# A change to a kernel

A Trainium2 kernel in raw Bass. Each change is traced through the code before it is run; then its result is given, and at the end why.

## The inputs

From the reference program:

~~~python
kernel_name = 'mk_conv_preact_d4_conv_nchw1024_r2_3c9fa2'
~~~

The reference program's inputs, by name, type and shape:

~~~text
x: float32 [8, 512, 32, 32]
L0_conv_conv_w: float32 [512, 537]
L0_conv_conv_b: float32 [512]
L1_conv_in_proj_w: float32 [1536, 512]
L1_conv_in_proj_b: float32 [1536]
L1_conv_dw_w: float32 [512, 1, 3]
L1_conv_dw_b: float32 [512]
L1_conv_dbc_w: float32 [34, 512]
L1_conv_dbc_b: float32 [34]
L1_conv_A_log: float32 [2, 8]
L1_conv_Dparam: float32 [2]
L1_conv_mobius: float32 [2, 4]
L1_conv_out_proj_w: float32 [512, 512]
L1_conv_out_proj_b: float32 [512]
L2_conv_weight: float32 [512, 512]
L2_conv_bias: float32 [512, 1]
L3_conv_weight: float32 [512, 512]
L3_conv_bias: float32 [512, 1]
~~~

## The kernel

This version passes the check below. Parts that the changes do not touch are left out, as marked.

~~~python
from contextlib import ExitStack
import numpy as np
import concourse.bass as bass
from concourse import mybir
F32, F16, I32 = mybir.dt.float32, mybir.dt.float16, mybir.dt.int32
ALU, ACT, AX = mybir.AluOpType, mybir.ActivationFunctionType, mybir.AxisListType
P = 128
B, C, H, W = 8, 512, 32, 32
N = H * W
KC = C // P
HALF = 512
NT = N // P
S, HEADS = 8, 2
DH = C // HEADS
J = 1 + 2 * S
ROW = DH + J
# ... lines 17 to 26 left out
def constants():
    v = np.arange(P)
    parts = {}
    parts["ident"] = np.eye(P)
    parts["upto"] = v[:, None] <= v[None, :]
    parts["after"] = v[:, None] > v[None, :]
    same8 = (v[:, None] // T8) == (v[None, :] // T8)
    parts["same8"] = same8
    parts["after8"] = same8 & (v[:, None] > v[None, :])
    parts["group_mean"] = ((v[:, None] // 16) == (v[None, :] // 16)) / 16.0
    parts["ones"] = np.ones((P, P))
    blocks = [(s, size) for size in (128, 64, 32, 16) for s in range(0, P, size)]
    left, right = np.zeros((P, HEADS, G)), np.zeros((P, HEADS, G))
    keep = np.ones((P, HEADS))
    for h in range(HEADS):
        groups = [g for g in range(G) if g != FAR_GROUP[h]]
        for g, (s, size) in zip(groups, blocks):
            left[s:s + size // 2, h, g] = 1
            right[s + size // 2:s + size, h, g] = 1
        left[:, h, FAR_GROUP[h]] = right[:, h, FAR_GROUP[h]] = 1
        keep[FAR_GROUP[h] * S:(FAR_GROUP[h] + 1) * S, h] = 0
    parts["left"], parts["right"] = left, right
    parts["off_left"], parts["off_right"] = BIG * (1 - left), BIG * (1 - right)
    parts["keep"] = keep
    parts["within8"] = (v[:, None] % T8) <= np.arange(T8)[None, :]
    parts["eq8"] = (v[:, None] % T8) == np.arange(T8)[None, :]
    parts["block16"] = (v[:, None] // T8) == np.arange(P // T8)[None, :]
    n = np.arange(N).reshape(NT, P).T
    y, x = n // W, n % W
    inside = np.zeros((P, NT, 5, 5))
    for r in range(5):
        for c in range(5):
            inside[:, :, r, c] = ((y + r - 2 >= 0) & (y + r - 2 < H) & (x + c - 2 >= 0) & (x + c - 2 < W))
    parts["inside"] = inside
# ... lines 61 to 66 stand in the diff
        a = np.asarray(a, np.float32).reshape(P, -1)
        at[name] = (pos, a.shape[1])
        pos += a.shape[1]
        cols.append(a)
    return at, np.concatenate(cols, axis=1)
def build(nc, d):
    at, packed = constants()
    with ExitStack() as ctx:
        def sb(name, shape, dt=F32):
            return ctx.enter_context(nc.sbuf_tensor(name, shape, dt))
        def sem(name):
            return ctx.enter_context(nc.semaphore(name))
        w_hi = {"L0": sb("w0_hi", [P, KC, C], F16), "in": sb("win_hi", [P, KC, 3 * C], F16),
                "L2": sb("w2_hi", [P, KC, C], F16), "L3": sb("w3_hi", [P, KC, C], F16)}
        w_lo = {"L0": sb("w0_lo", [P, KC, C], F16), "in": sb("win_lo", [P, KC, 3 * C], F16),
                "L2": sb("w2_lo", [P, KC, C], F16), "L3": sb("w3_lo", [P, KC, C], F16)}
        w_corr = sb("w_corr", [P, C], F16)
        w_out = sb("w_out", [P, KC, C])
        w_dbc = sb("w_dbc", [P, KC, HEADS * J])
        cst = sb("cst", [P, packed.shape[1]])
        def const(name):
            o, n = at[name]
            return cst[:, o:o + n]
        ident, upto, after, same8, after8 = map(const, ("ident", "upto", "after", "same8", "after8"))
        X = (sb("x_even", [P, KC, N]), sb("x_odd", [P, KC, N]))
        buf_a = sb("buf_a", [P, KC * N])
        buf_b = sb("buf_b", [P, KC * N + 16])
        gate = sb("gate", [P, KC, N])
        res = sb("res", [P, KC, N])
        rows = sb("rows", [P, HEADS * NT * ROW])
        work = sb("work", [P, 2 * N])
        work2 = sb("work2", [P, 7 * DH])
        scan_tmp = sb("scan_tmp", [P, 2 * NT * T8 * S])
        mv = sb("mv", [P, 2, NT, G])
        mv8 = sb("mv8", [P, NT, T8])
        md8 = sb("md8", [P, NT * T8])[:, :]
        gam = sb("gam", [S, HEADS, NT])
        a_col = sb("a_col", [S, HEADS])
        sm = sb("sm", [P, 8, 16])
        bn = [sb(f"bn{g}", [P, KC, 2, 6]) for g in range(4)]
        st = [sb(f"st{g}", [P, KC, 6]) for g in range(4)]
        shift = sb("shift", [P, 2, KC])
        minus_half = sb("minus_half", [P, 1])[:, :]
# ... lines 110 to 115 stand in the diff
        norm_row = sb("norm_row", [NT, P])[:, :]
        zero_pad = sb("zero_pad", [2, REACH])[:, :]
        def pair(t):
            v = t[:, 0:KC * N].bitcast(F16).rearrange("p (a k n) -> p a k n", a=2, k=KC)
            return v[:, 0], v[:, 1]
        a_hi, a_lo = pair(buf_a)
        b_hi, b_lo = pair(buf_b)
        gn_hi_of = (a_hi, a_hi, b_hi, b_hi)
        gn_lo_of = (a_lo, a_lo, b_lo, b_lo)
        conv_in = buf_b[:, 0:KC * (N + 2)].rearrange("p (b n) -> p b n", b=KC)
        conv_out = res[:, 2:4, :]
        yscan = buf_b[:, 0:KC * N].rearrange("p (h c d) -> p h c d", h=HEADS, c=NT)
        rows4 = rows[:, :].rearrange("p (h t r) -> p h t r", h=HEADS, t=NT)
        ytok = [rows[:, h * NT * ROW:h * NT * ROW + NT * DH].rearrange("p (t d) -> p t d", t=NT)
                for h in range(HEADS)]
        gram = rows[:, 0:NT * PITCH].rearrange("p (t w) -> p t w", t=NT)
        near = rows[:, NT * PITCH:NT * (PITCH + 2 * REACH + 1)].rearrange("p (t j) -> p t j", t=NT)
        near_shifts = bass.AP(near.tensor, near.offset, [list(near.ap[0]), [2 * REACH + 1, NT], [W, 5], [1, 5]])
        factors = rows[:, NT * (PITCH + 2 * REACH + 1):NT * (PITCH + 2 * REACH + 1) + 2 * NT * TAPS] \
            .rearrange("p (a t k) -> p a t k", a=2, t=NT)
        corr_tok = work2[:, 3 * HALF:3 * HALF + NT * TAPS].rearrange("p (t k) -> p t k", t=NT)
        arg8 = scan_tmp[:, 0:NT * T8 * S].rearrange("p (a s) -> p a s", s=S)
        mvc = scan_tmp[:, NT * T8 * S:].rearrange("p (c t s) -> p c t s", c=NT, t=T8)
        corr3 = scan_tmp[:, 0:NT * 96].rearrange("p (t a k) -> p t a k", t=NT, a=3)
        def scratch(z):
            v = X[1 - z][:, :, :].rearrange("p k n -> p (k n)")
            return [v[:, a * N:(a + 1) * N] for a in range(4)]
        mmat = work[:, 0:N]
        diag = work[:, N:2 * N]
        normed = work[:, :].rearrange("p (b n) -> p b n", b=2)
        tmp = work2[:, 0:3 * HALF].rearrange("p (b n) -> p b n", b=3)
        diag_room = scan_tmp[:, NT * 96:NT * 96 + 2 * P].rearrange("p (b n) -> p b n", b=2)
        hst = work2[:, :].rearrange("p (c d) -> p c d", c=7)
        bdbc_sb = sb("bdbc_sb", [P, HEADS * J])
        ps = [ctx.enter_context(nc.psum_tensor(f"bank{i}", [P, HALF], F32)) for i in range(8)]
        gn_ps = [ps[7][:, 2 * KC * g:2 * KC * (g + 1)].rearrange("p (k a) -> p k a", k=KC) for g in range(4)]
        norm_ps = ps[7][0:NT, P:2 * P]
        shift_ps = ps[6]
        gram_bank = (1, 2, 5, 6)
        gram_ps = lambda t: ps[gram_bank[t // 2]][:, (t % 2) * WIN:(t % 2 + 1) * WIN]
        tok_banks = ((4, 5), (6, 3))
        yt_bank = ((5, 6), (3, 4), (3, 3), (4, 4))
        dh_bank = lambda c: (5, 6, 0, 5)[c // 2]
        factor_bank = ((3, 5), (5, 3))
        in_bank = (3, 4, 6, 1, 2, 1, 2, 1, 2, 1, 4, 5, 6, 3, 2, 1, 4, 5) + (2, 1) * 3
        out_bank = (0, 1, 2, 5, 6, 0, 3, 4)
        l2_bank = (3, 4, 0, 1, 2, 5, 3, 4)
        l0_bank = (0, 1, 2, 5, 3, 4, 0, 1)
        l3_bank = (2, 5, 3, 4, 0, 1, 2, 5)
# ... lines 165 to 170 stand in the diff
        WI = {"L0": 0, "in": 1, "L2": 2, "L3": 3}
        names = """w_in_L0 w_in_in w_in_L2 w_in_L3 w_hi_L0 w_hi_in w_hi_L2 w_hi_L3 w_lo_L0 w_lo_in w_lo_rest
            w_sc_in w_max w_maxc w_maxt w_maxr w_maxb w_scl w_corrz mob_in par_in rest_in cst_in score_out score_in0 score_in1
            p_abcd p_sqrt p_count p_zero p_score p_rank a_in a_exp x_in x_out early_in
            pad_zero pad_out gram_mm gram_d norm_t norm_max norm_pow norm_row norm_out norm_in norm_m gram_ev gram_pad
            gram_out0 gram_out1 gram_out2 gram_out3 gram_in corr_msk corr_t corr_cp corr_lo
# ... lines 177 to 183 stand in the diff
                   gram_mm=NT, gram_d=NT, norm_t=1, norm_max=2, norm_pow=2, norm_row=1, norm_out=16, norm_in=16, norm_m=2, gram_ev=NT,
                   gram_pad=5, gram_out0=16, gram_out1=16, gram_out2=16, gram_out3=16, gram_in=16 * NT, corr_msk=1, corr_t=2, corr_cp=2, corr_lo=2,
                   l0_done=8, l0_evac=8, l0_add_pool=4, l0_add_dve=4, in_done=24, in_evac=24, out_done=8, out_evac=8, out_add=8,
                   l2_done=8, l2_add=8, l3_done=8, l3_add=8,
                   conv_pad=1, conv_mac=3 * KC, conv_act=KC, tok_mm=KC, tok_ev=KC, dbc_mm=1, sp_z=2,
                   sp_dve=10, sp_act=2, row_ready=1, scattered0=16 * NT, scattered1=16 * NT, scanrows0=16, scanrows1=16,
# ... lines 190 to 196 stand in the diff
                    f"gn_bias{g}": 1, f"gn_hi{g}": KC, f"gn_norm{g}": KC, f"gn_split{g}": KC}
        CMP_STEPS = 3 + 2 * NT - 1 + 1
        SCORES = 5 + 2 * 14
        def wait(eng, name, m, n):
            if n:
                eng.wait_ge(s[name], m * per[name] + n)
        def images(eng, image):
            image(0, 0)
            with eng.Fori(0, (B - 2) // 2) as j:
                image(2 * j + 1, 1)
                image(2 * j + 2, 0)
            image(B - 1, 1, True)
        def l0_added(eng, m, u):
            wait(eng, "l0_add_pool", m, (u + 2) // 2)
            wait(eng, "l0_add_dve", m, (u + 1) // 2)
        def half_of(u):
            o, half = divmod(u, 2)
            return o, slice(half * HALF, (half + 1) * HALF)
        def out_unit_of(u):
            half, o = divmod(u, KC)
            return o, slice(half * HALF, (half + 1) * HALF)
        def in_unit_at(q):
            part, u = divmod(q, 8)
            return (part,) + half_of(u)
# ... lines 221 to 234 left out
        cmp_room = flat(gate)[:, 6 * C:6 * C + N // 2]
        score_col = md8[:, 0:HEADS * NT]
        counts = sm[:, 0:3, :]
        mob = sb("mob", [P, 40])
        rank_sum = sb("rank_sum", [P, HEADS * NT])
        wmax = sb("wmax", [P, 17])
        @block.sync
        def _(eng):
# ... lines 243 to 246 left out
            for k in range(KC):
                eng.dma_start(X[0][:, k, :], d["x"][0, k * P:(k + 1) * P, :]).then_inc(s["x_in"], 16)
# ... lines 249 to 254 left out
            eng.dma_start(bass.AP(d_norm.tensor, d_norm.offset, [[N + REACH, 2], [1, REACH]]), zero_pad).then_inc(s["pad_out"], 16)
# ... lines 256 to 258 left out
            def correlation(m):
                wait(eng, "gram_pad", m, 5)
                def band_in(pair):
                    wait(eng, f"gram_out{pair}", m, 16)
                    for t in (2 * pair, 2 * pair + 1):
                        band = bass.AP(d_gram.tensor, d_gram.offset + t * P * PITCH, [[PITCH + 1, P], [W, 5], [1, 5]])
                        eng.dma_start(corr_tok[:, t, :].rearrange("p (r c) -> p r c", r=5), band).then_inc(s["gram_in"], 16)
                def norms_around():
                    wait(eng, "norm_row", m, 1)
                    eng.dma_start(d_norm[0, REACH:REACH + N].rearrange("(t p) -> t p", t=NT), norm_row).then_inc(s["norm_out"], 16)
                    wait(eng, "norm_out", m, 16)
                    around = bass.AP(d_norm.tensor, d_norm.offset, [[1, P], [P, NT], [1, 2 * REACH + 1]])
                    eng.dma_start(near, around).then_inc(s["norm_in"], 16)
                for pair in range(NT // 2):
                    wait(eng, "gram_ev", m, 2 * pair + 2)
                    eng.dma_start(d_gram[2 * pair:2 * pair + 2].rearrange("t p w -> p t w"),
                                  gram[:, 2 * pair:2 * pair + 2, :]).then_inc(s[f"gram_out{pair}"], 16)
                    if pair:
                        band_in(pair - 1)
                if is_first(m):
                    norms_around()
                    band_in(NT // 2 - 1)
                else:
                    band_in(NT // 2 - 1)
                    norms_around()
            def image(m, z, last=False):
                first = is_first(m)
                def early(k):
                    eng.dma_start(normed[:, k % 2, :], d["x"][bass.ds(m + 1, 1), k * P:(k + 1) * P, :].rearrange("a p n -> (a p) n")).then_inc(s["early_in"], 16)
                if not (first or last):
                    wait(eng, "gn_split1", m, KC)
                    early(0)
                    early(1)
                    wait(eng, "gn_raw0", m + 1, 4)
                    early(2)
                    early(3)
# ... lines 295 to 309 stand in the diff
                    eng.dma_start(d["out"][bass.ds(m, 1), k * P:(k + 1) * P, :].rearrange("a p n -> (a p) n"), X[z][:, k, :]).then_inc(s["x_out"], 16)
            correlation(0)
            eng.wait_ge(s["p_score"], SCORES)
            for h in range(HEADS):
                eng.dma_start(d_score[h], score_col[:, NT * h:NT * h + NT]).then_inc(s["score_out"], 16)
            eng.wait_ge(s["score_out"], 16 * HEADS)
            for h in range(HEADS):
                eng.dma_start(score_rows[h], d_score[h].rearrange("p q -> (p q)").unsqueeze(0).broadcast_to([P, N])).then_inc(s[f"score_in{h}"], 16)
            eng.wait_ge(s["w_lo_L0"], KC + 1)
            weights("L2")
            weights("L3")
            images(eng, image)
            eng.wait_ge(s["x_out"], B * per["x_out"])
        @block.gpsimd
        def _(eng):
            eng.memset(corr_stage, 0.0).then_inc(s["w_corrz"], 1)
            eng.memset(zero_pad, 0.0).then_inc(s["pad_zero"], 1)
            eng.memset(minus_half, -0.5).then_inc(s["half_in"], 1)
            eng.wait_ge(s["half_in"], 1)
            def rstd(m, g):
                wait(eng, f"gn_var{g}", m, 3)
                eng.tensor_tensor(st[g][:, :, 4], st[g][:, :, 3], minus_half.broadcast_to([P, KC]), ALU.pow).then_inc(s[f"gn_rstd{g}"], 1)
            def chunk_rstd(m, g, k):
                wait(eng, f"gn_var{g}", m, 4 * k + 3)
                eng.tensor_tensor(st[g][:, k:k + 1, 4], st[g][:, k:k + 1, 3], minus_half, ALU.pow).then_inc(s[f"gn_rstd{g}"], 1)
            def pads(m):
                eng.memset(gram[:, :, 0:2], 0.0).then_inc(s["gram_pad"], 1)
                eng.memset(gram[:, :, 2 + WIN:PITCH], 0.0).then_inc(s["gram_pad"], 1)
                eng.memset(gram[:, 0, 2:2 + 64], 0.0).then_inc(s["gram_pad"], 1)
                eng.memset(gram[:, NT - 1, 2 + WIN - 64:2 + WIN], 0.0).then_inc(s["gram_pad"], 1)
                eng.memset(corr3[:, :, :, TAPS:], 0.0).then_inc(s["gram_pad"], 1)
            def norms(m):
                for half in range(2):
                    wait(eng, "norm_max", m, half + 1)
                    c = slice(half * NT // 2, (half + 1) * NT // 2)
                    eng.tensor_tensor(square[:, 1, c], square[:, 0, c], minus_half.broadcast_to([P, NT // 2]), ALU.pow).then_inc(s["norm_pow"], 1)
            def l0_add(m, z, u):
                o, c = half_of(u)
                wait(eng, "l0_evac", m, u + 1)
                eng.tensor_tensor(X[z][:, o, c], X[z][:, o, c], tmp[:, u % 3, :], ALU.add).then_inc(s["l0_add_pool"], 1)
# ... lines 350 to 355 stand in the diff
                    eng.wait_ge(s["w_lo_in"], KC)
                else:
                    wait(eng, "l3_done", m - 1, 8)
                eng.nop(nofuse=True)
                eng.memset(conv_in[:, :, 0:N + 2:N + 1], 0.0).then_inc(s["conv_pad"], 1)
                l0_added(eng, m, 7)
                eng.nop(nofuse=True)
                eng.memset(hst, 0.0).then_inc(s["h_zero"], 1)
                wait(eng, "row_ready", m, 1)
                wait(eng, "tok_ev", m, KC)
                eng.nop(nofuse=True)
                for h in range(HEADS):
                    if h and not (first or last):
                        rstd(m + 1, 0)
                    if first:
                        eng.wait_ge(s["p_rank"], h + 1)
                        eng.nop(nofuse=True)
# ... lines 373 to 378 stand in the diff
                    eng.tensor_tensor(diag.rearrange("p (c b t) -> p c b t", c=NT, t=T8),
# ... lines 380 to 396 stand in the diff
                    wait(eng, "yt_mm", m, 2 * KC)
                    eng.nop(nofuse=True)
                    pads(m + 1)
                    rstd(m, 2)
                    norms(m + 1)
                    rstd(m, 3)
                    l0_adds(m + 1, 1 - z)
                    rstd(m + 1, 1)
                else:
                    for g in (2, 3):
                        for k in range(KC):
                            chunk_rstd(m, g, k)
            rstd(0, 0)
            pads(0)
            norms(0)
            def in_low(n):
                k, v = wchunks["in"][n]
                eng.wait_ge(s["w_hi_in"], n + 1)
                eng.tensor_tensor(w_lo["in"][:, k, :], v, w_hi["in"][:, k, :], ALU.subtract).then_inc(s["w_lo_in"], 1)
            in_low(0)
            l0_add(0, 0, 0)
            in_low(1)
            l0_add(0, 0, 2)
            in_low(2)
# ... lines 421 to 426 left out
        def _(eng):
# ... lines 428 to 433 left out
            eng.dma_start(par[:, TAP:TAP + 3 * KC], d["taps"]).then_inc(s["par_in"], 16)
            eng.dma_start(bdbc_sb[:, :], d["bdbc"].broadcast_to([P, HEADS * J])).then_inc(s["par_in"], 16)
            eng.dma_start(mob[:, 24:40], d["alog"].broadcast_to([P, 16])).then_inc(s["a_in"], 16)
            eng.dma_start(par[:, 56:58], d["dpar"].broadcast_to([P, 2])).then_inc(s["a_in"], 16)
            for h in range(HEADS):
                eng.dma_start(a_col[:, h:h + 1], d["alog_col"][h]).then_inc(s["a_in"], 16)
            eng.wait_ge(s["p_abcd"], 3)
            act(mob[:, 20:22], mob[:, 18:20], ACT.Sqrt).then_inc(s["p_sqrt"], 1)
            scale = lambda name: par[:, SCL + WI[name]:SCL + WI[name] + 1]
            def l0_weights():
                eng.wait_ge(s["w_scl"], 4)
                for k, v in wchunks["L0"]:
                    act(w_hi["L0"][:, k, :], v, ACT.Copy, scale=scale("L0")).then_inc(s["w_hi_L0"], 1)
                for t in range(NT):
                    a, z = (64 if t == 0 else 0), (WIN - 64 if t == NT - 1 else WIN)
                    wait(eng, "gram_mm", 0, (t | 1) + 1)
                    act(gram[:, t, 2 + a:2 + z], gram_ps(t)[:, a:z], ACT.Copy).then_inc(s["gram_ev"], 1)
                for r in range(3):
                    act(w_corr[32 * r:32 * r + 32, :], corr_stage[32 * r:32 * r + 32, :], ACT.Copy, scale=par[32 * r:32 * r + 32, SCL:SCL + 1]).then_inc(s["w_hi_L0"], 1)
            def inv(name):
                return par[:, INV + WI[name]:INV + WI[name] + 1]
            def normalize(m, g, k, x, by_chunk=False):
                if k == 0 or by_chunk:
                    wait(eng, f"gn_bias{g}", m, k + 1 if by_chunk else 1)
# ... lines 458 to 465 stand in the diff
                act(normed[:, k % 2, :], x[:, k, :], ACT.Identity, bias=st[g][:, k, 5:6], scale=st[g][:, k, 4:5]).then_inc(s[f"gn_norm{g}"], 1)
            def in_weights(n):
                eng.wait_ge(s["w_scl"], 8)
                k, v = wchunks["in"][n]
                act(v, v, ACT.Copy, scale=scale("in")).then_inc(s["w_sc_in"], 1)
                eng.wait_ge(s["w_sc_in"], n + 1)
                act(w_hi["in"][:, k, :], v, ACT.Copy).then_inc(s["w_hi_in"], 1)
            def rest_weights():
                eng.wait_ge(s["w_scl"], 12)
                for name in ("L2", "L3"):
                    for k, v in wchunks[name]:
                        act(w_hi[name][:, k, :], v, ACT.Copy, scale=scale(name)).then_inc(s["w_hi_" + name], 1)
            def shifts_copy(m, half):
                wait(eng, "corr_t", m, half + 1)
                act(corr[0:96, half * HALF:(half + 1) * HALF], shift_ps[0:96, :], ACT.Copy).then_inc(s["corr_cp"], 1)
            def l0_evac(m, u):
                o, _ = half_of(u)
                wait(eng, "l0_done", m, u + 1)
                if u >= 3:
                    l0_added(eng, m, u - 3)
                act(tmp[:, u % 3, :], ps[l0_bank[u]][:, :], ACT.Relu, bias=par[:, B0 + o:B0 + o + 1], scale=inv("L0")).then_inc(s["l0_evac"], 1)
            def out_evac(m, u):
                o, _ = out_unit_of(u)
                wait(eng, "out_done", m, u + 1)
# ... lines 490 to 492 left out
            def in_evac(m, q):
# ... lines 494 to 501 left out
                if part == 1:
                    wait(eng, "in_evac", m, q + 1)
                    act(dst, dst, ACT.Silu).then_inc(s["silu2"], 1)
# ... lines 505 to 513 left out
            def image(m, z, last=False):
                first = is_first(m)
# ... lines 516 to 521 left out
                def first_tap(k):
                    if first:
# ... lines 524 to 527 left out
                        act(conv_out[:, k % 2, :], conv_in[:, k, 1:N + 1], ACT.Identity, bias=par[:, BCONV + k:BCONV + k + 1],
# ... lines 529 to 553 left out
                if first:
# ... lines 555 to 568 left out
                def scan_factors(h):
                    for half in range(2):
                        wait(eng, "fac_tp", m, 4 * h + half + 1)
                        act(pT[:, half * HALF:(half + 1) * HALF], ps[factor_bank[h][0] + half][:, :], ACT.Copy,
                            scale=const("keep")[:, h:h + 1]).then_inc(s["fac_ptq"], 1)
# ... lines 574 to 576 left out
                def scan_y(h, j):
                    wait(eng, "y_mm", m, 4 * h + j + 1)
                    act(yscan[:, h, 2 * j:2 * j + 2, :], ps[3 + j % 2][:, :].rearrange("p (c d) -> p c d", c=2),
                        ACT.Copy).then_inc(s["y_ev"], 1)
# ... lines 581 to 598 left out
                if first:
# ... lines 600 to 605 left out
                elif not last:
# ... lines 607 to 625 left out
                if not last:
# ... lines 627 to 664 left out
        def _(eng):
# ... lines 666 to 684 left out
            xs, ys = const("grid")[:, 0:NT], const("grid")[:, NT:2 * NT]
# ... lines 686 to 725 left out
            def scales(first, n, rnd, between=None):
# ... lines 727 to 733 left out
                scl = par[:, SCL + first:SCL + first + n].bitcast(I32)
                invs = par[:, INV + first:INV + first + n].bitcast(I32)
                eng.tensor_copy(par[:, SCL + first:SCL + first + n], ps[7][:, 0:n]).then_inc(s["w_scl"], 1)
# ... lines 737 to 799 left out
            def split(m, g, k, last=False):
                wait(eng, f"gn_hi{g}", m, k + 1)
                wait(eng, f"gn_norm{g}", m, k + 1)
                hi, lo = (a_hi, a_lo) if g == 3 and last else (gn_hi_of[g], gn_lo_of[g])
                TT(lo[:, k, :], normed[:, k % 2, :], hi[:, k, :], ALU.subtract).then_inc(s[f"gn_split{g}"], 1)
            def input_stats(m, z):
                wait(eng, "x_in", m, per["x_in"])
# ... lines 807 to 831 left out
            scales(0, 1, 0, lambda: split(0, 0, 0))
            split(0, 0, 1)
            score_step(0)
            score_step(1)
            split(0, 0, 2)
            score_step(2)
            split(0, 0, 3)
# ... lines 839 to 858 left out
            def small_factors():
# ... lines 860 to 865 left out
                for h in range(HEADS):
                    TS(deq8[:, h, :], const("eq8"), par[:, 56 + h:57 + h], None, ALU.mult)
            cmp_row = cmp_room.bitcast(F16).rearrange("p (n t) -> p n t", t=NT)
            def rank_step(h, t):
# ... lines 870 to 893 left out
                if t == NT - 1:
# ... lines 895 to 899 left out
                    eng.tensor_copy(rank[:, h, :], own).then_inc(s["p_rank"], 1)
# ... lines 901 to 914 left out
            def largest(m, half):
                c = slice(half * NT // 2, (half + 1) * NT // 2)
# ... lines 917 to 921 left out
            def corr_factors(m):
                wait(eng, "norm_in", m, 16)
                TT(factors[:, 0].rearrange("p t (r c) -> p t r c", r=5),
                   near_shifts,
                   const("inside").rearrange("p (t r c) -> p t r c", t=NT, r=5), ALU.mult).then_inc(s["norm_m"], 1)
# ... lines 927 to 933 left out
            def corr_low(m, half):
                wait(eng, "corr_cp", m, half + 1)
                c = slice(half * HALF, (half + 1) * HALF)
# ... lines 937 to 965 left out
            def image(m, z, last=False):
                first = is_first(m)
                for k in range(KC):
                    if first and k == 1:
                        rest_scales()
                    if first:
# ... lines 972 to 978 left out
                    if not first:
                        TS(dst, src[:, 1:N + 1], w[1], par[:, BCONV + k:BCONV + k + 1], ALU.mult, ALU.add).then_inc(s["conv_mac"], 1)
                    wait(eng, "conv_mac", m, 3 * k + 1)
                    STT(dst, src[:, 0:N], w[0], dst, ALU.mult, ALU.add).then_inc(s["conv_mac"], 1)
                    wait(eng, "conv_mac", m, 3 * k + 2)
                    STT(dst, src[:, 2:N + 2], w[2], dst, ALU.mult, ALU.add).then_inc(s["conv_mac"], 1)
                if first:
                    ranks(1)
                if not (first or last):
# ... lines 988 to 1020 left out
                if first:
                    ranks(8)
                if not (first or last):
# ... lines 1024 to 1027 left out
                if first:
# ... lines 1029 to 1034 left out
                if not (first or last):
# ... lines 1036 to 1039 left out
                def gated(n, k, half):
                    wait(eng, "yt_mm", m, n + 1)
                    wait(eng, "silu2", m, 8)
                    wait(eng, "in_evac", m, 16 + 2 * k + 2)
                    c = slice(half * HALF, (half + 1) * HALF)
                    TT(gate[:, k, c], ps[yt_bank[k][half]][:, :], gate[:, k, c], ALU.mult).then_inc(s["y_gate"], 1)
                    wait(eng, "y_gate", m, n + 1)
                    TT(gate[:, k, c], gate[:, k, c], res[:, k, c], ALU.add).then_inc(s["y_res"], 1)
# ... lines 1048 to 1051 left out
                if first:
# ... lines 1053 to 1055 left out
                if first:
                    variance(m + 1, 0)
                elif not last:
                    split(m + 1, 0, 0)
                gated(6, 2, 1)
                gated(7, 3, 1)
                if first:
                    bias(m + 1, 0)
                elif not last:
                    split(m + 1, 0, 1)
                if last:
                    last_layers(m, z)
                    return
                for u in range(8):
                    out_unit(m, z, u)
                    if first and 2 < u < 7:
                        split(m + 1, 0, u - 3)
                    if u == 0 and not first:
                        split(m + 1, 0, 2)
                    if u == 2 and not first:
                        split(m + 1, 0, 3)
# ... lines 1077 to 1092 left out
                for k in range(KC):
                    diagonal_of(m + 1, k)
                    gram_evac(m + 1, 4 + k)
                    split(m, 2, k)
# ... lines 1097 to 1117 left out
                split(m, 3, 0)
                split(m, 3, 1)
                l0_unit(m + 1, 1 - z, 0)
                l0_unit(m + 1, 1 - z, 1)
                split(m, 3, 2)
                l0_unit(m + 1, 1 - z, 2)
                split(m, 3, 3)
# ... lines 1125 to 1133 left out
                for u in range(1, 4):
                    add_unit(m, z, u, 3)
                    split(m + 1, 1, u - 1)
                split(m + 1, 1, 3)
                for u in range(4, 8):
                    add_unit(m, z, u, 3)
            def last_layers(m, z):
                for u in range(8):
                    if u == 7:
                        split(m, 2, 0)
# ... lines 1144 to 1149 left out
                split(m, 2, 1)
                chunk_bias(m, 2, 3)
                split(m, 2, 2)
                split(m, 2, 3)
                for u in range(8):
# ... lines 1155 to 1160 left out
                    if 5 <= u < 7:
                        split(m, 3, u - 5, True)
                chunk_bias(m, 3, 3)
                split(m, 3, 2, True)
                split(m, 3, 3, True)
# ... lines 1166 to 1170 left out
            def scan_masks(m, h):
# ... lines 1172 to 1175 left out
                left = const("left").rearrange("p (h g) -> p h g", h=HEADS)[:, h]
                right = const("right").rearrange("p (h g) -> p h g", h=HEADS)[:, h]
                TT(mv[:, 0], dtg, left.unsqueeze(1).broadcast_to([P, NT, G]), ALU.mult).then_inc(s["fac_mv"], 1)
                TT(mv[:, 1], dtg, right.unsqueeze(1).broadcast_to([P, NT, G]), ALU.mult).then_inc(s["fac_mv"], 1)
                TT(mv8[:, :, :], dt.unsqueeze(2).broadcast_to([P, NT, T8]),
                   const("within8").unsqueeze(1).broadcast_to([P, NT, T8]), ALU.mult).then_inc(s["fac_mv"], 1)
                TT(mvc[:, :, :, :], cst_c.unsqueeze(2).broadcast_to([P, NT, T8, S]),
                   const("eq8").unsqueeze(1).unsqueeze(3).broadcast_to([P, NT, T8, S]), ALU.mult).then_inc(s["fac_mv"], 1)
            def scan_factors(m, h, z):
# ... lines 1185 to 1188 left out
                wait(eng, "dh_mm", m, 4 * h)
# ... lines 1190 to 1202 left out
                for half in range(2):
                    c = slice(4 * half, 4 * half + 4)
# ... lines 1205 to 1215 left out
                TT(m8, m8, const("within8").unsqueeze(1).broadcast_to([P, NT, T8]), ALU.mult).then_inc(s["fac_8"], 1)
                wait(eng, "fac_8", m, 5 * h + 4)
                TT(m8, m8, deq8[:, h, :].unsqueeze(1).broadcast_to([P, NT, T8]), ALU.add).then_inc(s["fac_8"], 1)
            def scan_states(m, h):
                far = FAR_GROUP[h] * S
                hp = slice(far, far + S)
                if h == 0:
                    wait(eng, "h_zero", m, 1)
                else:
                    wait(eng, "y_mm", m, 4 * h)
                for c in range(NT - 1):
                    wait(eng, "dh_mm", m, 4 * h + c // 2 + 1)
# ... lines 1228 to 1236 left out
                for half in range(2):
                    wait(eng, "mm_m", m, 2 * h + half + 1)
                    c = slice(half * HALF, (half + 1) * HALF)
# ... lines 1240 to 1269 left out
            split(0, 1, 0)
            maxima("L3", [v for _, v in wchunks["L3"]][0:2], 13)
            split(0, 1, 1)
            maxima("L3", [v for _, v in wchunks["L3"]][2:4], 15)
            split(0, 1, 2)
            split(0, 1, 3)
            images(eng, image)
        @block.tensor
        def _(eng):
# ... lines 1279 to 1281 left out
            def exchange(rnd, n):
# ... lines 1283 to 1285 left out
                mm(ps[7][:, 0:n], const("ones")[0:n, :], par[0:n, WMAX:WMAX + n], True, True).then_inc(s["w_maxb"], 1)
            def gn_sum(m, g):
                wait(eng, f"gn_stat{g}", m, per[f"gn_stat{g}"])
                mm(gn_ps[g], const("group_mean"), st[g][:, :, 0:2], True, True).then_inc(s[f"gn_sum{g}"], 1)
            def chunk_sum(m, g, k):
# ... lines 1291 to 1293 left out
                mm(gn_ps[g][:, k, :], const("group_mean"), st[g][:, k, 0:2], True, True).then_inc(s[f"gn_sum{g}"], 1)
            def passes(wname, col, g, k, c, bank, start, stop, last=False):
                oc = slice(col * P, (col + 1) * P)
                his, los = (a_hi, a_lo) if g == 3 and last else (gn_hi_of[g], gn_lo_of[g])
# ... lines 1298 to 1301 left out
            def gram_of(m, between=None):
                if is_first(m):
                    for k in range(KC):
                        wait(eng, "gn_split0", m, k + 1)
                        for t in range(NT):
                            a, z = (64 if t == 0 else 0), (WIN - 64 if t == NT - 1 else WIN)
                            tok, win = slice(t * P, (t + 1) * P), slice(t * P - 64 + a, t * P - 64 + z)
# ... lines 1309 to 1314 left out
                for t in range(NT):
                    a, z = (64 if t == 0 else 0), (WIN - 64 if t == NT - 1 else WIN)
                    tok, win = slice(t * P, (t + 1) * P), slice(t * P - 64 + a, t * P - 64 + z)
# ... lines 1318 to 1345 left out
            def layer(m, stage, bank_ready, after_second=None, after_fifth=None, last=False):
                banks = (l2_bank, l3_bank)[stage - 2]
                for k in range(KC):
                    wait(eng, f"gn_split{stage}", m, k + 1)
                    for u in range(4):
# ... lines 1351 to 1353 left out
                        ins = passes(f"L{stage}", o, stage, k, c, banks[u], k == 0, k == KC - 1, last)
                        if k == KC - 1:
                            ins.then_inc(s[f"l{stage}_done"], 1)
                    if last and k == 0:
# ... lines 1358 to 1360 left out
                for u in range(4, 8):
                    o, c = half_of(u)
                    bank_ready(u)
                    for k in range(KC):
                        ins = passes(f"L{stage}", o, stage, k, c, banks[u], k == 0, k == KC - 1, last)
# ... lines 1366 to 1368 left out
                    if last and stage == 2:
                        if 4 <= u < 7:
                            chunk_sum(m, 3, u - 4)
            def image(m, z, last=False):
                first = is_first(m)
                pfac, qfac, pT, qT = scratch(z)
                def in_step(q, k):
                    part, o, c = in_unit_at(q)
                    if k == 0:
                        if q < 5 and q != 2 and not first:
# ... lines 1379 to 1383 left out
                    if q == 0:
                        wait(eng, "gn_split1", m, k + 1)
                        if first:
# ... lines 1387 to 1397 left out
                def tokens(k):
                    wait(eng, "conv_act", m, k + 1)
                    if first and k == 0:
                        eng.wait_ge(s["rest_in"], 32)
                    if k == 0:
                        wait(eng, "in_evac", m, 2)
                        if not first:
# ... lines 1405 to 1420 left out
                if first:
# ... lines 1422 to 1430 left out
                if not (first or last):
                    gn_sum(m + 1, 0)
                filler(4)
                def scan_sums(h):
# ... lines 1435 to 1438 left out
                    offl = const("off_left").rearrange("p (h g) -> p h g", h=HEADS)[:, h].unsqueeze(1).broadcast_to([P, NT, G])
                    offr = const("off_right").rearrange("p (h g) -> p h g", h=HEADS)[:, h].unsqueeze(1).broadcast_to([P, NT, G])
# ... lines 1441 to 1447 left out
                    mm(b7[0:S, 320:328], const("ones")[:, 0:S], r[:, :, DH], True, True).then_inc(s["fac_mm"], 1)
# ... lines 1449 to 1455 left out
                def factor_rows(h, a):
# ... lines 1457 to 1461 left out
                    if h and a == 1:
                        wait(eng, "y_ev", m, 4)
# ... lines 1464 to 1469 left out
                def scan_inner(h):
                    r = rows4[:, h]
                    for half in range(2):
# ... lines 1473 to 1476 left out
                        ins.then_inc(s["mm_m"], 1)
                    far = FAR_GROUP[h] * S
                    for c in range(NT - 1):
# ... lines 1480 to 1485 left out
                        if c % 2 == 1 or c == NT - 2:
                            ins.then_inc(s["dh_mm"], 1)
                def scan_y(h):
                    r = rows4[:, h]
                    for c in range(NT):
                        j = c // 2
                        wait(eng, "m_ev", m, 2 * h + 2)
                        if j >= 2:
                            wait(eng, "y_ev", m, 4 * h + j - 1)
                        out = ps[3 + j % 2][:, (c % 2) * DH:(c % 2 + 1) * DH]
                        ins = mm(out, mmat[:, c * P:(c + 1) * P], r[:, c, 0:DH], True, c == 0)
                        if c > 0:
                            wait(eng, "h_st", m, 7 * h + c)
                            ins = mm(out, qT[:, c * P:(c + 1) * P], hst[:, c - 1, :], False, True)
                        if c % 2 == 1:
                            ins.then_inc(s["y_mm"], 1)
                scan_sums(0)
                piece(6)
                factor_rows(0, 0)
                piece(2)
                factor_rows(0, 1)
                scan_inner(0)
                scan_sums(1)
                filler(1)
                scan_y(0)
                factor_rows(1, 0)
                piece(2)
                factor_rows(1, 1)
                scan_inner(1)
                piece(6)
                scan_y(1)
                def y_chunk(k, half):
                    if k == 0 and half == 0:
# ... lines 1519 to 1525 stand in the diff
                        ins = eng.transpose(ps[yt_bank[k][half]][:, (t % 4) * P:(t % 4 + 1) * P],
                                            ytok[k // 2][:, t, (k % 2) * P:(k % 2 + 1) * P], ident)
                    ins.then_inc(s["yt_mm"], 1)
                def out_part(u, k):
                    o, c = out_unit_of(u)
                    return mm(ps[out_bank[u]][:, :], w_out[:, k, o * P:(o + 1) * P], gate[:, k, c], k == 0, k == KC - 1)
                for k in (0, 1):
                    y_chunk(k, 0)
                    y_chunk(k, 1)
                piece(1)
                wait(eng, "in_evac", m, 23)
                for k in (0, 1):
                    wait(eng, "y_res", m, 2 * k + 1)
                    out_part(0, k)
                    out_part(2, k)
                piece(3)
                out_part(3, 0)
                out_part(3, 1)
                wait(eng, "in_evac", m, 24)
                out_part(1, 0)
                out_part(1, 1)
                y_chunk(2, 0)
                y_chunk(3, 0)
                wait(eng, "y_res", m, 4)
                out_part(4, 0)
                out_part(4, 1)
                if first:
                    gn_sum(m + 1, 0)
                wait(eng, "y_res", m, 5)
                out_part(0, 2)
                out_part(1, 2)
                wait(eng, "y_res", m, 6)
# ... lines 1558 to 1563 left out
                wait(eng, "y_res", m, 7)
                out_part(4, 2)
                wait(eng, "y_res", m, 8)
                out_part(4, 3).then_inc(s["out_done"], 1)
                for u in range(5, 8):
                    if u == 5:
                        wait(eng, "out_evac", m, 1)
                    else:
                        wait(eng, "y_gate", m, u + 1)
# ... lines 1573 to 1575 left out
                    if last:
                        chunk_sum(m, 2, u - 5)
                if not last:
                    wait(eng, "out_evac", m, 5)
                    gram_of(m + 1, lambda: gn_sum(m, 2))
                def l2_bank_ready(u):
                    if u < 3:
                        wait(eng, "out_evac", m, (7, 8, 6)[u])
                    elif u < 6:
                        if not last:
# ... lines 1586 to 1588 left out
                if first:
                    eng.wait_ge(s["w_lo_rest"], 2 * KC)
                layer(m, 2, l2_bank_ready, after_fifth=None if last else lambda: norm_rows(m + 1), last=last)
                if not last:
# ... lines 1593 to 1611 left out
                def l3_bank_ready(u):
                    if last:
# ... lines 1614 to 1618 left out
                layer(m, 3, l3_bank_ready, after_second=None if last else lambda: gn_sum(m + 1, 1), last=last)
# ... lines 1620 to 1650 left out
def kernel(**inputs):
    import concourse.bacc as bacc
    from concourse.bass_utils import run_bass_kernel_spmd as run
    g = {k: np.asarray(v) for k, v in inputs.items()}
# ... lines 1655 to 1658 left out
    arrays = {
        "x": g["x"].reshape(B, C, N),
# ... lines 1661 to 1677 left out
    for name, a in arrays.items():
        feed["in_" + name] = a = np.ascontiguousarray(a)
        d[name] = nc.dram_tensor("in_" + name, a.shape, mybir.dt.from_np(a.dtype), kind="ExternalInput").ap()
    d["out"] = nc.dram_tensor("out_x", (B, C, N), F32, kind="ExternalOutput").ap()
# ... lines 1682 to 1684 left out
~~~

## The check

Each version is built for the chip and then run in the instruction-level simulator with its race detector on. The run must end, and the outputs must be finite and agree with the reference within bounds. A version can fail by a data race, a semaphore race, a deadlock, NaN or inf, wrong values, a read of memory that it has not written, or a refusal by the build. The simulator fills memory that was never written with NaN and refuses most reads of bytes that still belong to an earlier tile.

## Change 1, to the kernel above

~~~diff
--- before.py
+++ after.py
@@ -61,6 +61,7 @@
     step = np.arange(W - 1, dtype=np.float32) / np.float32(W - 1)
     line = np.concatenate([np.float32(-1) * (np.float32(1) - step) + step, [np.float32(1)]]).astype(np.float32)
     parts["grid"] = np.concatenate([line[x], line[y]], axis=1)
+    parts["token"] = np.repeat(n[:, :, None], 2, axis=2).astype(np.int32).view(np.float32)
     at, cols = {}, []
     pos = 0
     for name, a in parts.items():
@@ -110,6 +111,7 @@
         par = sb("par", [P, 64])
         corr = sb("corr", [P, 2 * HALF], F16)
         rank = sb("rank", [P, HEADS, NT], I32)
+        order = sb("order", [P, HEADS, NT, 2], I32)
         deq8 = sb("deq8", [P, HEADS, T8])
         amat = sb("amat", [P, HEADS, S])
         square = sb("square", [P, 2, NT])
@@ -165,6 +167,7 @@
         d_gram = nc.dram_tensor("d_gram", (NT, P, PITCH), F32, kind="Internal").ap()
         d_norm = nc.dram_tensor("d_norm", (1, N + 2 * REACH), F32, kind="Internal").ap()
         d_scan = [nc.dram_tensor(f"d_scan{h}", (N, ROW), F32, kind="Internal").ap() for h in range(HEADS)]
+        d_order = [nc.dram_tensor(f"d_order{h}", (N, 2), I32, kind="Internal").ap() for h in range(HEADS)]
         d_score = [nc.dram_tensor(f"d_score{h}", (P, NT), F32, kind="Internal").ap() for h in range(HEADS)]
         d_y = [nc.dram_tensor(f"d_y{h}", (N, DH), F32, kind="Internal").ap() for h in range(HEADS)]
         B0, BIN, BCONV, BOUT, BL2, BL3, TAP, WMAX, SCL, INV = 0, 4, 16, 20, 24, 28, 32, 44, 48, 52
@@ -177,7 +180,7 @@
             l0_done l0_evac l0_add_pool l0_add_dve in_done in_evac out_done out_evac out_add l2_done l2_add l3_done l3_add
             conv_pad conv_mac conv_act tok_mm tok_ev dbc_mm sp_z sp_dve sp_act row_ready scattered0 scattered1 scanrows0 scanrows1
             fac_mv fac_mm fac_arg fac_exp fac_gam fac_pq fac_8 fac_diag fac_tp fac_ptq mm_m m_ev dh_mm h_zero h_st y_mm y_ev y_out0 y_out1 y_in00 y_in01 y_in10 y_in11
-            yt_mm y_gate y_res silu2 half_in""".split()
+            yt_mm y_gate y_res silu2 half_in order_out order_in""".split()
         gn_names = [f"gn_{what}{g}" for g in range(4) for what in ("raw", "stat", "sum", "var", "rstd", "bias", "hi", "norm", "split")]
         s = {n: sem(n) for n in names + gn_names}
         per = dict(x_in=16 * KC, early_in=16 * KC, x_out=16 * KC,
@@ -190,7 +193,7 @@
                    fac_mv=8, fac_mm=2 * HEADS, fac_arg=3 * HEADS, fac_exp=3 * HEADS, fac_gam=HEADS, fac_pq=3 * HEADS,
                    fac_8=5 * HEADS, fac_diag=HEADS, fac_tp=4 * HEADS, fac_ptq=4 * HEADS, mm_m=2 * HEADS,
                    m_ev=2 * HEADS, dh_mm=4 * HEADS, h_zero=1, h_st=7 * HEADS, y_mm=4 * HEADS, y_ev=4 * HEADS,
-                   y_out0=64, y_out1=64, y_in00=8 * NT, y_in01=8 * NT, y_in10=8 * NT, y_in11=8 * NT, yt_mm=2 * KC, y_gate=2 * KC, y_res=2 * KC, silu2=8)
+                   y_out0=16 * NT, y_out1=16 * NT, y_in00=16, y_in01=16, y_in10=16, y_in11=16, yt_mm=2 * KC, y_gate=2 * KC, y_res=2 * KC, silu2=8)
         for g in range(4):
             offset = 1 if g >= 2 else 0
             per |= {f"gn_raw{g}": 3 * KC, f"gn_stat{g}": 2 + offset, f"gn_sum{g}": 1, f"gn_var{g}": 3 + offset, f"gn_rstd{g}": 1,
@@ -295,15 +298,28 @@
                 for h in range(HEADS):
                     wait(eng, f"scattered{h}", m, 16 * NT)
                     eng.dma_start(rows4[:, h], d_scan[h].rearrange("(c p) r -> p c r", p=P)).then_inc(s[f"scanrows{h}"], 16)
-                for h in range(HEADS):
-                    for j in range(4):
-                        wait(eng, "y_ev", m, 4 * h + j + 1)
-                        eng.dma_start(d_y[h].rearrange("(c p) r -> p c r", p=P)[:, 2 * j:2 * j + 2, :],
-                                      yscan[:, h, 2 * j:2 * j + 2, :]).then_inc(s[f"y_out{h}"], 16)
+                if first:
+                    for h in range(HEADS):
+                        eng.wait_ge(s["order_out"], 16 * NT * (h + 1))
+                        eng.dma_start(order[:, h], d_order[h].rearrange("(c p) r -> p c r", p=P)).then_inc(s["order_in"], 16)
+                def y_load(h):
+                    wait(eng, "y_mm", m, 4 * (h + 1))
+                    wait(eng, f"y_out{h}", m, 16 * NT)
+                    for half in range(2):
+                        t = slice(half * NT // 2, (half + 1) * NT // 2)
+                        eng.dma_start(ytok[h][:, t, :], d_y[h].rearrange("(t p) r -> p t r", p=P)[:, t, :]).then_inc(s[f"y_in{h}{half}"], 16)
+                def x_load(k):
+                    eng.dma_start(X[1 - z][:, k, :], d["x"][bass.ds(m + 1, 1), k * P:(k + 1) * P, :].rearrange("a p n -> (a p) n")).then_inc(s["x_in"], 16)
+                y_load(0)
                 if not last:
+                    wait(eng, "mm_m", m, 2 * HEADS)
+                    wait(eng, "dh_mm", m, 4 * HEADS)
+                    for k in range(KC - 1):
+                        x_load(k)
                     wait(eng, "y_mm", m, 4 * HEADS)
-                    for k in range(KC):
-                        eng.dma_start(X[1 - z][:, k, :], d["x"][bass.ds(m + 1, 1), k * P:(k + 1) * P, :].rearrange("a p n -> (a p) n")).then_inc(s["x_in"], 16)
+                    x_load(KC - 1)
+                y_load(1)
+                if not last:
                     correlation(m + 1)
                 for k in range(KC):
                     wait(eng, "l3_add", m, 2 * k + 2)
@@ -350,6 +366,10 @@
             def l0_adds(m, z):
                 for u in range(0, 8, 2):
                     l0_add(m, z, u)
+            def order_out(h, tiles):
+                for t in tiles:
+                    eng.indirect_dma_start(d_order[h], bass.IndirectOffsetOnAxis(ap=rank[:, h, t:t + 1], axis=0),
+                                           const("token")[:, 2 * t:2 * t + 2].bitcast(I32), None).then_inc(s["order_out"], 16)
             def image(m, z, last=False):
                 first = is_first(m)
                 if first:
@@ -373,6 +393,8 @@
                     for t in range(NT):
                         eng.indirect_dma_start(d_scan[h], bass.IndirectOffsetOnAxis(ap=rank[:, h, t:t + 1], axis=0),
                                                rows4[:, h, t, :], None).then_inc(s[f"scattered{h}"], 16)
+                    if first:
+                        order_out(0, range(5 * h, 5 + 3 * h))
                 def diagonal(h):
                     wait(eng, "fac_8", m, 5 * h + 5)
                     wait(eng, "m_ev", m, 2 * h)
@@ -380,17 +402,23 @@
                                       md8[:, :].rearrange("p (c t) -> p c t", c=NT).unsqueeze(2).broadcast_to([P, NT, 16, T8]),
                                       const("block16").unsqueeze(1).unsqueeze(3).broadcast_to([P, NT, 16, T8]),
                                       ALU.mult).then_inc(s["fac_diag"], 1)
-                def gather(h):
-                    wait(eng, f"y_out{h}", m, 64)
-                    wait(eng, "y_mm", m, 4 * (h + 1))
+                def y_scatter(h, j):
+                    wait(eng, "y_ev", m, 4 * h + j + 1)
                     eng.nop(nofuse=True)
-                    for t in range(NT):
-                        eng.indirect_dma_start(ytok[h][:, t, :], None, d_y[h],
-                                               bass.IndirectOffsetOnAxis(ap=rank[:, h, t:t + 1], axis=0)).then_inc(s[f"y_in{h}{2 * t // NT}"], 16)
+                    for c in (2 * j, 2 * j + 1):
+                        eng.indirect_dma_start(d_y[h], bass.IndirectOffsetOnAxis(ap=order[:, h, c, 0:1], axis=0),
+                                               yscan[:, h, c, :], None).then_inc(s[f"y_out{h}"], 16)
                 diagonal(0)
+                if first:
+                    order_out(1, range(NT))
+                    eng.wait_ge(s["order_in"], 16 * HEADS)
+                y_scatter(0, 0)
+                y_scatter(0, 1)
                 diagonal(1)
-                gather(0)
-                gather(1)
+                y_scatter(0, 2)
+                y_scatter(0, 3)
+                for j in range(4):
+                    y_scatter(1, j)
                 if first:
                     rstd(m + 1, 0)
                 if not last:
@@ -458,8 +486,8 @@
                 if k == 0 and g == 0:
                     wait(eng, "x_in", m, per["x_in"])
                 if k == 0 and g == 2:
-                    wait(eng, "y_out0", m, 64)
-                    wait(eng, "y_out1", m, 64)
+                    wait(eng, "y_out0", m, 16 * NT)
+                    wait(eng, "y_out1", m, 16 * NT)
                 act((a_hi if g == 3 and by_chunk else gn_hi_of[g])[:, k, :], x[:, k, :], ACT.Identity, bias=st[g][:, k, 5:6], scale=st[g][:, k, 4:5]).then_inc(s[f"gn_hi{g}"], 1)
                 if k >= 2:
                     wait(eng, f"gn_split{g}", m, k - 1)
@@ -1519,7 +1547,7 @@
                         wait(eng, "h_st", m, 7 * HEADS)
                     if k == 1 and half == 0:
                         wait(eng, "y_ev", m, 4 * HEADS)
-                    wait(eng, f"y_in{k // 2}{half}", m, 8 * NT)
+                    wait(eng, f"y_in{k // 2}{half}", m, 16)
                     if k >= 2:
                         wait(eng, "y_gate", m, (3, 4, 5, 6)[2 * half + k - 2])
                     for t in range(4 * half, 4 * half + 4):
~~~

### Trace

1. The hunks in order.
   - constants: a `token` block, 16 int32 columns seen as F32.
   - SBUF: `order` [P, 2, 8, 2] I32, 128 bytes per partition.
   - DRAM: `d_order[h]` (N, 2) I32.
   - Semaphores: `order_out`, `order_in` added. `y_out{h}` goes from 64 to 128 per image, `y_in{h}{half}` from 64 to 16.
   - sync: the stores of `yscan` are removed. Loads of `order`, `y_load(h)` and a split `x_load` are added.
   - gpsimd: `order_out(h, tiles)` scatters token numbers by `rank`. `gather` gives way to `y_scatter(h, j)`.
   - ScalarE: `y_out` waits become 128.
   - TensorE: `y_in` wait becomes 16.

2. Token contents. `n` is [P, NT] with n[p, t] = 128t + p, and repeating on axis 2 gives (P, 8, 2). `np.asarray(a, np.float32)` on a float32 view keeps the bits, and concatenation copies them. Columns 2t and 2t+1 hold the token, so `const("token")[:, 2*t:2*t+2].bitcast(I32)` yields it. Both sides are int32, so no cast enters the DMA.

3. Inverse permutation. The old gather took row `rank[token]` of sorted `d_y`. The new one writes `d_order[rank[token]] = token`. After `rearrange("(c p) r -> p c r")`, `order[p, h, c, 0]` is the token of sorted row 128c + p. `yscan[:, h, c, :]` holds the same sorted row and goes to `d_y[token]`. `y_load` reads token 128t + p into partition p, slot t. The values agree, and ranks that form a permutation give unique scatter indices.

4. Coverage of `order_out(0, range(5 * h, 5 + 3 * h))`: h=0 gives 0..4, h=1 gives 5..7, together eight tiles. `order_out(1, range(NT))` gives eight more. Increments: 8 x 16 = 128 for head 0, 128 for head 1. `p_rank` is waited at h+1 before each group, so the rank reads are covered.

5. Does y_load match its counts? `y_scatter` issues two DMAs for each of j=0..3, so 8 x 16 = 128 = `16 * NT` per head and image. Each half has one load of 16, and the TensorE wait is m*16 + 16. The ScalarE wait for overwriting `b_hi` asks for all 128 of both heads, so `yscan` has been read by then. Counts agree.

6. Could the load into `ytok[0]` overwrite `rows` while scan products still read it? `y_load(0)` waits `y_mm` at 4, which follows head 0's products, and `ytok[0]` spans 8 x 256 = 2048 of head 0's 8 x 273 columns. Head 1 starts at 2184. `y_load(1)` waits `y_mm` at 8. No overlap with live rows.

7. Can early `x_load` damage scratch? Scratch pieces 0..3 are pfac, qfac, pT, qT on `X[1 - z]`. `scan_y` uses only qT of these, which is k=3. Pieces 0..2 load after `mm_m` at 4 and `dh_mm` at 8, both full counts, and k=3 keeps the `y_mm` 8 wait. The pfac and qfac transposes precede these products on TensorE. The visible readers are covered.

8. Can it hang? gpsimd: `diagonal(0)`, `order_out(1)`, wait `order_in` 32, y_scatter(0,0), y_scatter(0,1), `diagonal(1)`, the rest. Sync reaches the order loads after `scattered0/1`, both issued earlier. `y_ev` 1 and 2 come from head 0, which needs only `diagonal(0)`. Sync holds in `y_load(0)` until `y_out0` 128, and y_scatter(0,2) and (0,3) need head 0's `y_ev` plus `diagonal(1)`, whose factors come from `scanrows1`, already issued. No cycle appears in the printed lines.

9. Is the load of `order[:, 0]` ordered after all of head 0's scatters? Sync in image 0:
   `eng.wait_ge(s["order_out"], 16 * NT * (h + 1))`
   At h=0 the threshold is 128, at h=1 it is 256. One semaphore serves both heads, and all 16 scatters increment it. The question is whether head 1's scatters can be in flight while the 128 wait is pending.

10. Following gpsimd between the groups: `order_out(0, 5..7)`, then `diagonal(0)`, which waits `fac_8` at 5 and `m_ev` at 0, then `order_out(1, range(NT))`. `fac_8` comes from VectorE's head 0 factors, which rest on `scanrows0`, which rests on `scattered0`. None of these is `order_out`. Sync issues `scanrows0` before reaching the 128 wait, so `diagonal(0)` can be passed without that wait being passed. Nothing printed makes gpsimd wait for the first 128.

11. Does the shared queue close it? The Trainium skill's DMA page says two DMAs through the same engine are not ordered in completion, that nothing orders DMAs across the 16 engines, and that when DMAs in flight share a semaphore a threshold can be met by the later one's early increments. Example: head 0's first seven scatters give 112. Tile 7 has 15 engines done, giving 127, and one engine of head 1's tile 0 supplies the 128th. Sync then reads `d_order[0]` while up to an engine's rows are missing. The h=1 wait at 256 is full and closes, but only for its own load.

12. Do the other groups have this shape? `y_out{h}` is split by head and waited in full. `y_in` is split by half. `order_in` is waited at 32, the full total of two loads. `scattered0/1` are split by head, and `gram_out0..3` by pair. Only `order_out` is waited at a partial count with the later increments unordered.

13. `d_y` across images: scatters of m+1 follow the scan, whose chain passes TensorE's waits on `y_in` of image m, so the old loads have finished. Space grows by 64 + 128 bytes per partition. The total cannot be formed from the printed lines. Indirect scatters are issued on GpSimd, as the skill asks.

14. Weighing: arithmetic, counts, overlays and progress hold. The fault left is the wait at 128 on `order_out`, which head 1's increments can meet in place of head 0's. It also leaves the read of `d_order[0]` unordered with its writes, but the ambiguity lies in the wait itself, so a semaphore race is the forecast first report. The remaining doubt is whether the detector treats scatters of one GpSimd queue as finishing in order.

Verdict before the run: it fails with a semaphore race (chance of passing: 30 in 100).

### Result

The version failed with a semaphore race.

~~~text
SemaphoreRace: SP (I-118) waits for semaphore $214 order_out >= 128, which can be met by Pool (I-555) (incremented it to 96), Pool (I-558) (incremented it to 112), Pool (I-561) (incremented it to 128) and also by Pool (I-561) (incremented it to 128), Pool (I-566) (incremented it to 144), Pool (I-569) (incremented it to 160): on hardware the wait may pass after either.
~~~

## Trying a fix

Steps 9 to 11 found this: the SP wait at 128 counts head 0's I-555, I-558 and I-561 (96, 112, 128), while I-566 and I-569 (144, 160) are head 1's scatters. Requiring all 256 for both loads suffices, since `y_scatter(0, 0)` already waits for both.

~~~diff
--- before.py
+++ after.py
@@ -301,5 +301,5 @@
                 if first:
                     for h in range(HEADS):
-                        eng.wait_ge(s["order_out"], 16 * NT * (h + 1))
+                        eng.wait_ge(s["order_out"], 16 * NT * HEADS)
                         eng.dma_start(order[:, h], d_order[h].rearrange("(c p) r -> p c r", p=P)).then_inc(s["order_in"], 16)
                 def y_load(h):
~~~

Both waits now ask for 256, the total of all 16 scatters, so no surplus increment can stand in. `order_out(1, range(NT))` needs neither load, and SP has issued both `scanrows` loads by then, so no cycle is added. No semaphore or memory is added. The risk left is a fault that the first report hid, such as the early `x_load` against readers in left-out lines. Chance of passing: 77 in 100.

The patched version passed the check.

The pass confirms the patch: the reported race is gone and no other fault showed, though it was not run on a chip. It cures the fault, since 256 is the full total of both heads' scatters. It gives up only the chance to load `order[:, 0]` while head 1's scatters are in flight, and the printed wait at `16 * HEADS` on `order_in` holds the first `y_scatter` for both loads anyway.

## Why change 1 failed

The rule that decides the case comes from the Trainium skill's DMA page: each DMA's engines post their increments independently, so with two DMAs in flight on one semaphore a threshold can be met by the later one's increments. Before the change there was no `order_out`, and the gathers took `rank` straight from SBUF. On a chip, SP could load rows of `d_order[0]` not yet written, and `y_scatter` would use them as offsets.

The trace in hindsight. The forecast was right, by the real cause. Steps 9 to 11 decided it, and they hold. The result settles step 14's doubt for this wait: the checker does not take the increments of these scatters of one Pool queue as landing in order. The pass of the patched version agrees with the forecast that arithmetic, overlays and progress hold, the early `x_load` of step 7 included, on the run made. Steps 8 and 10 leaned partly on unprinted VectorE lines for `fac_8`, and step 12 could not see every wait.

To carry over. When a change makes several groups of DMAs increment one semaphore and waits for each group's cumulative count, check that each increment an earlier wait does not count is ordered after that wait, or after the increments that the wait counts. Where neither holds, as for head 1's scatters here, wait for the total of the groups or give each group its own semaphore.
